# Routing weights computed inside their own step with tanh, their transposes moved to other PSUM banks, and the tensor queue reordered to match

A Trainium2 kernel in raw Bass, reviewed for correctness before it was run.

## The reference

~~~python
import numpy as np
import jax
import jax.numpy as jnp
def _softmax(x, axis=-1):
    return jax.nn.softmax(x, axis=axis)
def _gelu(x):
    return jax.nn.gelu(x, approximate=True)
def _silu(x):
    return jax.nn.silu(x)
def _sigmoid(x):
    return jax.nn.sigmoid(x)
def _layernorm(x, axis=-1, eps=1e-05):
    m = jnp.mean(x, axis=axis, keepdims=True)
    v = jnp.var(x, axis=axis, keepdims=True)
    return (x - m) / jnp.sqrt(v + eps)
def _scatter_add(tgt, idx, src, axis=0):
    return tgt.at[idx].add(src)
def _segment_sum(src, seg, n):
    return jax.ops.segment_sum(src, seg, n)
kernel_name = 'mk_adaln_d1_jaxref_r8_5c7f53'
def setup_inputs(seed: int=0):
    np.random.seed(seed)
    _w = jnp.asarray
    def _L0_attn_setup():
        import jax, jax.numpy as jnp
        import numpy as np
        D_MODEL = 128
        N_HEADS = 16
        D_HEAD = D_MODEL // N_HEADS
        WINDOW = 32
        key = jax.random.key(seed)
        ks = jax.random.split(key, 9)
        x = jax.random.normal(ks[0], (1, 512, D_MODEL), dtype=jnp.float32)
        s = 0.02
        params = {'q_w': jax.random.normal(ks[1], (D_MODEL, D_MODEL), jnp.float32) * s, 'q_b': jax.random.normal(ks[2], (D_MODEL,), jnp.float32) * s, 'k_w': jax.random.normal(ks[3], (D_MODEL, D_MODEL), jnp.float32) * s, 'k_b': jax.random.normal(ks[4], (D_MODEL,), jnp.float32) * s, 'v_w': jax.random.normal(ks[5], (D_MODEL, D_MODEL), jnp.float32) * s, 'v_b': jax.random.normal(ks[6], (D_MODEL,), jnp.float32) * s, 'o_w': jax.random.normal(ks[7], (D_MODEL, D_MODEL), jnp.float32) * s, 'o_b': jax.random.normal(ks[8], (D_MODEL,), jnp.float32) * s}
        return {'x': x, **params}
    _L0_attn_in = _L0_attn_setup()
    def _L0_ffn_setup():
        import jax, jax.numpy as jnp
        import numpy as np
        E, K, D = (8, 2, 128)
        B, S = (2, 512)
        def _layernorm(x, g, b, eps=1e-06):
            m = jnp.mean(x, axis=-1, keepdims=True)
            v = jnp.var(x, axis=-1, keepdims=True)
            return (x - m) * jax.lax.rsqrt(v + eps) * g + b
        key = jax.random.key(seed)
        ks = jax.random.split(key, 6)
        n = lambda k, shape, scale: jax.random.normal(k, shape, jnp.float32) * scale
        return {'x': n(ks[0], (B, S, D), 1.0), 'gate_w': n(ks[1], (D, E), 0.02), 'w1': n(ks[2], (E, D, 2 * D), 0.02), 'b1': jnp.zeros((E, 2 * D), jnp.float32), 'w2': n(ks[3], (E, 2 * D, D), 0.02), 'b2': jnp.zeros((E, D), jnp.float32), 'ln_g': jnp.ones((E, D), jnp.float32), 'ln_b': jnp.zeros((E, D), jnp.float32)}
    _L0_ffn_in = _L0_ffn_setup()
    _L0_c = _w((lambda *s: np.random.randn(*s).astype(np.float32) * 0.05)(2, 128))
    _L0_wmod = _w((lambda *s: np.random.randn(*s).astype(np.float32) * 0.05)(128, 6 * 128) * 128 ** (-0.5))
    _d = {'L0_attn_x': _L0_attn_in['x'], 'L0_attn_q_w': _L0_attn_in['q_w'], 'L0_attn_q_b': _L0_attn_in['q_b'], 'L0_attn_k_w': _L0_attn_in['k_w'], 'L0_attn_k_b': _L0_attn_in['k_b'], 'L0_attn_v_w': _L0_attn_in['v_w'], 'L0_attn_v_b': _L0_attn_in['v_b'], 'L0_attn_o_w': _L0_attn_in['o_w'], 'L0_attn_o_b': _L0_attn_in['o_b'], 'L0_ffn_gate_w': _L0_ffn_in['gate_w'], 'L0_ffn_w1': _L0_ffn_in['w1'], 'L0_ffn_b1': _L0_ffn_in['b1'], 'L0_ffn_w2': _L0_ffn_in['w2'], 'L0_ffn_b2': _L0_ffn_in['b2'], 'L0_ffn_ln_g': _L0_ffn_in['ln_g'], 'L0_ffn_ln_b': _L0_ffn_in['ln_b'], 'L0_c': _L0_c, 'L0_wmod': _L0_wmod}
    _x0 = _d['L0_attn_x']
    _d['L0_attn_x'] = jax.random.normal(jax.random.fold_in(jax.random.key(seed), 1), (2, 1024, 128), dtype=_x0.dtype)
    del _x0
    return _d
def reference(L0_attn_x, L0_attn_q_w, L0_attn_q_b, L0_attn_k_w, L0_attn_k_b, L0_attn_v_w, L0_attn_v_b, L0_attn_o_w, L0_attn_o_b, L0_ffn_gate_w, L0_ffn_w1, L0_ffn_b1, L0_ffn_w2, L0_ffn_b2, L0_ffn_ln_g, L0_ffn_ln_b, L0_c, L0_wmod):
    def _L0_attn_ref(x, q_w, q_b, k_w, k_b, v_w, v_b, o_w, o_b):
        import jax, jax.numpy as jnp
        import numpy as np
        D_MODEL = 128
        N_HEADS = 16
        D_HEAD = D_MODEL // N_HEADS
        WINDOW = 32
        B, S, D = x.shape
        scale = jnp.sqrt(jnp.float32(D_HEAD))
        q = (x @ q_w.T + q_b).reshape(B, S, N_HEADS, D_HEAD).transpose(0, 2, 1, 3)
        k = (x @ k_w.T + k_b).reshape(B, S, N_HEADS, D_HEAD).transpose(0, 2, 1, 3)
        v = (x @ v_w.T + v_b).reshape(B, S, N_HEADS, D_HEAD).transpose(0, 2, 1, 3)
        scores = jnp.einsum('bhqd,bhkd->bhqk', q, k) / scale
        idx = jnp.arange(S)
        row = idx[:, None]
        col = idx[None, :]
        masked = (col > row) | (row - col >= min(WINDOW, S))
        scores = jnp.where(masked[None, None], -jnp.inf, scores)
        attn = jax.nn.softmax(scores, axis=-1)
        attn = jnp.nan_to_num(attn, nan=0.0)
        out = jnp.einsum('bhqk,bhkd->bhqd', attn, v)
        out = out.transpose(0, 2, 1, 3).reshape(B, S, D)
        return out @ o_w.T + o_b
    def _L0_ffn_ref(x, gate_w, w1, b1, w2, b2, ln_g, ln_b):
        import jax, jax.numpy as jnp
        import numpy as np
        E, K, D = (8, 2, 128)
        B, S = (2, 512)
        def _layernorm(x, g, b, eps=1e-06):
            m = jnp.mean(x, axis=-1, keepdims=True)
            v = jnp.var(x, axis=-1, keepdims=True)
            return (x - m) * jax.lax.rsqrt(v + eps) * g + b
        orig_shape = x.shape
        xt = x.reshape(-1, orig_shape[-1])
        scores = xt @ gate_w
        ew, ei = jax.lax.top_k(scores, K)
        ew = jax.nn.softmax(ew, axis=-1)
        mask = ei[None, :, :] == jnp.arange(E)[:, None, None]
        wE = jnp.sum(ew[None, :, :] * mask, axis=-1)
        h = jax.nn.gelu(jnp.einsum('td,edf->etf', xt, w1) + b1[:, None, :], approximate=False)
        o = jnp.einsum('etf,efd->etd', h, w2) + b2[:, None, :]
        y = _layernorm(xt[None, :, :] + o, ln_g[:, None, :], ln_b[:, None, :])
        out = jnp.einsum('et,etd->td', wE, y)
        return out.reshape(orig_shape)
    x = L0_attn_x
    mod = (_silu(L0_c) @ L0_wmod).reshape(L0_c.shape[0], 6, 1, -1)
    sa, ca, ga, sb, cb, gb = (mod[:, 0], mod[:, 1], mod[:, 2], mod[:, 3], mod[:, 4], mod[:, 5])
    ga = (2 * (ga >= 0) - 1) * jnp.maximum(jnp.abs(ga), 0.25)
    gb = (2 * (gb >= 0) - 1) * jnp.maximum(jnp.abs(gb), 0.25)
    h = _layernorm(x, axis=-1) * (1 + ca) + sa
    x = x + ga * _L0_attn_ref(h, L0_attn_q_w, L0_attn_q_b, L0_attn_k_w, L0_attn_k_b, L0_attn_v_w, L0_attn_v_b, L0_attn_o_w, L0_attn_o_b)
    h = _layernorm(x, axis=-1) * (1 + cb) + sb
    x = x + gb * _L0_ffn_ref(h, L0_ffn_gate_w, L0_ffn_w1, L0_ffn_b1, L0_ffn_w2, L0_ffn_b2, L0_ffn_ln_g, L0_ffn_ln_b)
    return x
_drawn_inputs = setup_inputs
def setup_inputs(seed=0):
    import zlib
    import numpy as np
    out = dict(_drawn_inputs(seed))
    spreads = {'L0_ffn_b1': (0.0, 0.8),
     'L0_ffn_b2': (0.0, 1.812),
     'L0_ffn_ln_g': (1.0, 0.2),
     'L0_ffn_ln_b': (0.0, 0.454)}
    factors = {'L0_attn_q_w': 8.0,
     'L0_attn_q_b': 8.0,
     'L0_attn_k_w': 8.0,
     'L0_attn_k_b': 64.0,
     'L0_attn_v_w': 8.0,
     'L0_attn_v_b': 8.0,
     'L0_attn_o_w': 8.0,
     'L0_attn_o_b': 8.0,
     'L0_ffn_w1': 8.0,
     'L0_ffn_w2': 7.571}
    for name, (base, spread) in spreads.items():
        noise = np.random.default_rng([zlib.crc32(name.encode()), seed]).standard_normal(out[name].shape)
        drawn = base * np.exp(spread * noise) if base else spread * noise
        out[name] = jnp.asarray(drawn.astype(out[name].dtype))
    for name, factor in factors.items():
        out[name] = (out[name] * factor).astype(out[name].dtype)
    return out
~~~

## The kernel before

This version passed the check below.

Parts that the change does not touch are left out, as marked.

~~~python
import numpy as np
import concourse.bass as bass
from concourse import mybir
from contextlib import ExitStack
BATCH, SEQ, D = 2, 1024, 128
HEADS, DH, WINDOW = 16, 8, 32
EXPERTS, FF = 8, 256
P = 128
STEP = 256
TILES = STEP // P
STEPS = BATCH * SEQ // STEP
PER_BATCH = SEQ // STEP
BLK = WINDOW
KEYS = 2 * BLK
NBLK = STEP // BLK
GROUPS, HG = 4, 4
GC = HG * DH
QUARTERS = GROUPS
PAIRS = NBLK // 2
UNITS = NBLK
ROW = BLK + SEQ
CH = FF // P
HALF = EXPERTS // 2
VP = DH + 1
LN1_EPS, LN2_EPS, FFN_EPS = 1e-5, 1e-5, 1e-6
def build(nc, t, out):
    fp32, f32r = mybir.dt.float32, mybir.dt.float32r
    bf16, fp16, u32 = mybir.dt.bfloat16, mybir.dt.float16, mybir.dt.uint32
    ALU = mybir.AluOpType
    ACT = mybir.ActivationFunctionType
    AX = mybir.AxisListType.X
    ctx = ExitStack()
    with ctx:
        def sb(name, shape, dt=fp32):
            return ctx.enter_context(nc.sbuf_tensor(name, shape, dt))
        def sem(name):
            return ctx.enter_context(nc.semaphore(name))
        X = sb("x_tokens", [P, STEPS * TILES, D])
        PACKS = {"mod": ((("cT", (BATCH,)), ("w_mod", (6, D))), P),
# ... lines 40 to 107 left out
        probT = sb("probT", [P, 2, PAIRS * P])
        rden = sb("rden", [P, NBLK * GROUPS])
        attn = sb("attn", [P, NBLK * GROUPS, DH])
        attnT = sb("attnT", [P, STEP])
        h2T = sb("h2T", [P, STEP])
        h2_hi = sb("h2_hi", [P, 2, STEP], f32r)
        h2_lo = sb("h2_lo", [P, 2, STEP], f32r)
        gsc = sb("gsc", [P, TILES, EXPERTS])
        gtop = sb("gtop", [P, TILES, 8])
        gidx = sb("gidx", [P, TILES, 8], u32)
        gidf = sb("gidf", [P, TILES, 2])
        gdif = sb("gdif", [P, TILES])
        gexp = sb("gexp", [P, TILES])
        gden = sb("gden", [P, TILES])
        gw = sb("gw", [P, TILES, 2])
        wsel = sb("wsel", [P, TILES, 2, EXPERTS])
        wexp = sb("wexp", [P, TILES, EXPERTS])
        wexpT = sb("wexpT", [P, STEP])
        hid = sb("hid", [P, EXPERTS, CH, STEP])
        zsq = sb("zsq", [P, 2, HALF * D])
        zss = sb("zss", [P, 2, HALF])
        zvar = sb("zvar", [P, 2, HALF])
        zrstd = sb("zrstd", [P, 2, HALF])
        zcoef = sb("zcoef", [P, 2, HALF])
        ypart = sb("ypart", [P, TILES, EXPERTS, D])
        yout = sb("yout", [P, TILES, D])
        def bank(name, shape=(P, 512), dt=fp32):
            return ctx.enter_context(nc.psum_tensor(name, list(shape), dt))
        S = [bank("score0"), bank("score1"), bank("score2"), bank("score3")]
        U = [bank("turns0"), bank("turns1")]
# ... lines 138 to 145 left out
        set_vec, set_b2, set_att, silu_s = sem("set_vec"), sem("set_b2"), sem("set_att"), sem("silu_s")
        w1_hi_s, w1_lo_s, w2_s, lng_s, gates_s = sem("w1_hi_s"), sem("w1_lo_s"), sem("w2_s"), sem("lng_s"), sem("gates_s")
        v_front, v_att, v_ffn = sem("v_front"), sem("v_att"), sem("v_ffn")
        p_front, p_att, p_ffn = sem("p_front"), sem("p_att"), sem("p_ffn")
        stats1, rstd1_s, xn1_s, xT_s = sem("stats1"), sem("rstd1_s"), sem("xn1_s"), sem("xT_s")
        hT_s, k_proj, k_ready = sem("hT_s"), sem("k_proj"), sem("k_ready")
        q_proj, q_ready, v_proj, v_ready = sem("q_proj"), sem("q_ready"), sem("v_proj"), sem("v_ready")
        scored, shifted, exped = sem("scored"), sem("shifted"), sem("exped")
        p_turned, p_out, pv_done = sem("p_turned"), sem("p_out"), sem("pv_done")
        attn_ready, o_done, x1_s = sem("attn_ready"), sem("o_done"), sem("x1_s")
        stats2, rstd2_s, xn2_s, x2T_s = sem("stats2"), sem("rstd2_s"), sem("xn2_s"), sem("x2T_s")
        h2_s, h2T_s = sem("h2_s"), sem("h2T_s")
        gate_done, g_out, gdif_s, gexp_s, wexp_s = sem("gate_done"), sem("g_out"), sem("gdif_s"), sem("gexp_s"), sem("wexp_s")
        wT_done, wT_out, lnb_done, lnb_out = sem("wT_done"), sem("wT_out"), sem("lnb_done"), sem("lnb_out")
        up_done, gelu_s, z_done, sq_s = sem("up_done"), sem("gelu_s"), sem("z_done"), sem("sq_s")
        ss_s, coef_s, u_done, y_s = sem("ss_s"), sem("coef_s"), sem("u_done"), sem("y_s")
        stored, b_o_s, xb_s = sem("stored"), sem("b_o_s"), sem("xb_s")
        bias_o, bias_o_s = sem("bias_o"), sem("bias_o_s")
        ss_act = sem("ss_act")
        y_last = sem("y_last")
        w2_mean_s = sem("w2_mean_s")
        mask_s, set_idle = sem("mask_s"), sem("set_idle")
        block = ctx.enter_context(nc.Block())
        def bc(ap, dim, n):
            return ap.unsqueeze(dim).to_broadcast([*ap.shape[:dim], n, *ap.shape[dim:]])
        def z_bank(f, q):
            return S[q] if f == STEPS - 1 and q > 1 else zB[q % 2]
        def here(n):
            return n // PER_BATCH, n % PER_BATCH * STEP
        def by_key(ap):
            return ap.rearrange("p (u k) -> p u k", k=KEYS)
        def steps(front, body):
            front(0)
            for i in range(STEPS + 1):
                body(i, i < STEPS, i > 0, i + 1 < STEPS)
        class Chain:
            def __init__(self, eng, s):
                self.eng, self.s, self.n = eng, s, 0
            def link(self, ins):
                self.n += 1
                ins.then_inc(self.s, 1)
                self.eng.wait_ge(self.s, self.n)
        F_LOADS = [(b2, "b2"), (ln_b, "ln_b")]
        ALL_F = 16 * (len(F_LOADS) + 1)
# ... lines 190 to 194 left out
        def _(sp):
# ... lines 196 to 216 left out
            for f in range(STEPS):
# ... lines 218 to 220 left out
                sp.dma_start(out_view[:, TILES * f:TILES * (f + 1), :], yout[:, :, :]).then_inc(stored, 16)
            sp.wait_ge(stored, 16 * STEPS)
        @block.gpsimd
        def _(pool):
# ... lines 225 to 236 left out
            g.memset(ln_bG[:, :, :], 0.0)
            g.memset(wexpT[:, :], 0.0).then_inc(pad_s, 1)
            pool.wait_ge(pad_s, 1)
            for half in range(2):
# ... lines 241 to 247 left out
            def add_b_o(n):
# ... lines 249 to 251 left out
                xs = X[:, TILES * n:TILES * (n + 1), :]
                g.tensor_tensor(xs, xs, bc(b_oG[:, n // PER_BATCH, :], 1, TILES), ALU.add).then_inc(xb_s, 1)
            def coefficients(f, q):
                half, tt, b = q // 2, q % 2, q % 2
# ... lines 256 to 263 left out
                cf.link(g.tensor_tensor(zrstd[:, b, :], zvar[:, b, :], mhalf[:, 0:HALF], ALU.pow))
                pool.wait_ge(wexp_s, f + 1)
                if 4 * f + q - 1 > 0:
                    pool.wait_ge(u_done, 4 * f + q - 1)
                g.tensor_tensor(zcoef[:, b, :], zrstd[:, b, :], wexp[:, tt, half * HALF:(half + 1) * HALF],
                                ALU.mult).then_inc(coef_s, 1)
            def add_experts(f, q):
                half, tt = q // 2, q % 2
                at = half * HALF
                pool.wait_ge(u_done, 4 * f + q + 1)
                for n in (2, 1):
                    cf.link(g.tensor_tensor(ypart[:, tt, at:at + n, :], ypart[:, tt, at:at + n, :],
                                            ypart[:, tt, at + n:at + 2 * n, :], ALU.add))
                if half == 1:
                    cf.link(g.tensor_tensor(ypart[:, tt, 0, :], ypart[:, tt, 0, :], ypart[:, tt, at, :], ALU.add))
                    pool.wait_ge(lnb_out, f + 1)
                    if tt == 0:
                        if f > 0:
# ... lines 282 to 303 left out
            def gated_ln(b):
# ... lines 305 to 307 left out
                g.tensor_tensor(ln_gG[:, b, :, :], ln_g[:, :, :], bc(gates[:, b, 1, :], 1, EXPERTS), ALU.mult)
                g.tensor_tensor(ln_bG[0:EXPERTS, b, :], ln_b[:, :], gates[0:EXPERTS, b, 1, :], ALU.mult).then_inc(lng_s, 1)
            def front(n):
                rstd_front(n)
# ... lines 312 to 314 left out
                set_w2()
            def body(i, att, ffn, nxt):
                n, f = i + 1, i - 1
                if nxt and i > 0:
# ... lines 319 to 348 left out
        def _(act):
            a = nc.scalar
            act.wait_ge(loaded_mod, 16)
            act.wait_ge(set_pool, 1)
            a.activation(silu_den[:, :], cT[:, :], ACT.Exp, scale=-1.0).then_inc(set_act, 1)
            def take_hT(n):
                act.wait_ge(xT_s, n + 1)
                b, at = here(n)
                a.activation(hT[:, b, at + BLK:at + BLK + STEP], U[0][:, 0:STEP], ACT.Identity, bias=modT[:, 0, b:b + 1],
                             scale=modT[:, 1, b:b + 1]).then_inc(hT_s, 1)
            def take_k(n):
                act.wait_ge(k_proj, n + 1)
                b, at = here(n)
                a.activation(kT[:, b, at + BLK:at + BLK + STEP], U[1][:, 0:STEP], ACT.Identity,
                             bias=b_qk[:, 1:2]).then_inc(k_ready, 1)
            def take_v(n):
                act.wait_ge(v_proj, n + 1)
                if n == 0:
                    act.wait_ge(set_pool, 4)
                if n > 1:
                    act.wait_ge(pv_done, 4 * n - 4)
                for half in range(2):
                    rows = slice(half * KEYS, (half + 1) * KEYS)
# ... lines 372 to 374 left out
            def exp(i, s):
                act.wait_ge(shifted, 4 * i + s + 1)
                if 4 * i + s - 3 > 0:
                    act.wait_ge(p_turned, 4 * i + s - 3)
                a.activation(prob[:, s, :], sdif[:, s, :], ACT.Exp, scale=float(DH) ** -0.5).then_inc(exped, 1)
            def take_probT(i, s):
                act.wait_ge(p_turned, 4 * i + s + 1)
                if 4 * i + s - 1 > 0:
                    act.wait_ge(pv_done, 4 * i + s - 1)
                a.activation(probT[:, s % 2, :], S[s][:, :], ACT.Copy).then_inc(p_out, 1)
            def square(f, q):
                act.wait_ge(z_done, 4 * f + q + 1)
                if f > 0:
                    act.wait_ge(ss_s, 2 * f)
                a.activation(zsq[:, q % 2, :], z_bank(f, q)[:, :], ACT.Square).then_inc(sq_s, 1)
            def exp_weight(f):
                act.wait_ge(gdif_s, f + 1)
                a.activation(gexp[:, :], gdif[:, :], ACT.Exp).then_inc(gexp_s, 1)
            def square_sum(f, q):
                act.wait_ge(z_done, 4 * f + q + 1)
                if 4 * f + q - 1 > 0:
                    act.wait_ge(coef_s, 4 * f + q - 1)
                for e in range(HALF):
                    last = a.activation(zsq[:, q % 2, e * D:(e + 1) * D], z_bank(f, q)[:, e * D:(e + 1) * D], ACT.Square,
                                        accum_out=zss[:, q % 2, e:e + 1])
                last.then_inc(ss_act, 1)
            def gelu_table():
                a.activation(table[:, :], one[:, :], ACT.Gelu)
            def gelu(i, e):
                act.wait_ge(up_done, 8 * i + e + 1)
                if e == 0:
                    if i > 0:
                        act.wait_ge(z_done, 4 * i)
                for c in range(CH):
                    last = a.activation(hid[:, e, c, :], U[(e + 1) % 2][:, c * STEP:(c + 1) * STEP], ACT.Gelu,
                                        bias=b1[:, e, c:c + 1])
                last.then_inc(gelu_s, 1)
            def front(n):
                act.wait_ge(set_att, 1)
                take_hT(n)
                take_k(n)
                take_v(n)
                act.wait_ge(loaded_ffn, 16)
                a.activation(ones_r[:, :], ones[:, :], ACT.Copy)
                a.activation(center_r[:, :], center[:, :], ACT.Copy)
                act.wait_ge(loaded_w1, 16)
                a.activation(w1_hi[:, :, :, :], w1[:, :, :, :], ACT.Copy).then_inc(w1_hi_s, 1)
            def body(i, att, ffn, nxt):
                n, f = i + 1, i - 1
                if i == STEPS:
                    exp_weight(f)
                    square_sum(f, 0)
                    square_sum(f, 1)
                    square_sum(f, 2)
                    square_sum(f, 3)
                if att:
                    exp(i, 0)
                if ffn and att:
                    exp_weight(f)
                if att:
                    exp(i, 1)
                    take_probT(i, 0)
                    exp(i, 2)
                if ffn and att:
                    square(f, 0)
                if att:
                    take_probT(i, 1)
                    exp(i, 3)
                    take_probT(i, 2)
                if nxt:
                    take_hT(n)
                if ffn and att:
# ... lines 447 to 451 left out
                if nxt:
                    take_v(n)
                if ffn and att:
                    square_sum(f, 2)
                if att:
                    gelu_table()
                if ffn and att:
                    square_sum(f, 3)
                if att:
                    gelu(i, 0)
                    gelu(i, 1)
                    gelu(i, 2)
                    gelu(i, 3)
                    gelu(i, 4)
                    gelu(i, 5)
                    gelu(i, 6)
                    gelu(i, 7)
            steps(front, body)
        @block.vector
        def _(dve):
            v = nc.vector
            pre = Chain(dve, set_vec)
            cn, ca, cf = Chain(dve, v_front), Chain(dve, v_att), Chain(dve, v_ffn)
            def split(hi, lo, src):
                pre.link(v.tensor_copy(hi, src))
# ... lines 477 to 489 left out
            def stats_front(n):
                dve.wait_ge(loaded_x if n == 0 else loaded_rest, 16)
                norm_stats(cn, TILES * n, mv1).then_inc(stats1, 1)
            def normed_front(n):
# ... lines 494 to 497 left out
            def mask_q(n):
# ... lines 499 to 504 left out
                last.then_inc(q_ready, 1)
            def shift(i, s):
                dve.wait_ge(scored, i + 1)
                sc = by_key(S[s][:, :])
                ca.link(v.reduce_max(smax[:, s % 2, :], sc, axis=AX))
                if 4 * i + s - 3 > 0:
                    dve.wait_ge(exped, 4 * i + s - 3)
                v.tensor_tensor(by_key(sdif[:, s, :]), sc, bc(smax[:, s % 2, :], 2, KEYS),
                                ALU.subtract).then_inc(shifted, 1)
            def take_pv(i):
                dve.wait_ge(pv_done, 4 * i + 4)
                pv = S[0][:, 0:NBLK * GROUPS * VP].rearrange("p (u v) -> p u v", v=VP)
                ca.link(v.reciprocal(rden[:, :], pv[:, :, DH]))
                ca.link(v.tensor_tensor(attn[:, :, :], pv[:, :, 0:DH], bc(rden[:, :], 2, DH), ALU.mult))
            def weights(f):
                dve.wait_ge(gexp_s, f + 1)
                cf.link(v.tensor_scalar(gden[:, :], gexp[:, :], 1.0, None, ALU.add))
                cf.link(v.reciprocal(gw[:, :, 0], gden[:, :]))
                cf.link(v.tensor_tensor(gw[:, :, 1], gexp[:, :], gw[:, :, 0], ALU.mult))
                for tt in range(TILES):
                    for j in range(2):
                        last = v.tensor_scalar(wsel[:, tt, j, :], iota[:, :], gidf[:, tt, j:j + 1],
                                               gw[:, tt, j:j + 1], ALU.is_equal, ALU.mult)
                cf.link(last)
                if f > 0:
                    dve.wait_ge(coef_s, 4 * f)
                if f > 0:
                    dve.wait_ge(wT_done, f)
                v.tensor_tensor(wexp[:, :, :], wsel[:, :, 0, :], wsel[:, :, 1, :], ALU.add).then_inc(wexp_s, 1)
            def weights_T(f):
                dve.wait_ge(wT_done, f + 1)
                if f > 0:
                    dve.wait_ge(lnb_done, f)
                if f == 0:
                    dve.wait_ge(pad_s, 1)
                v.tensor_copy(wexpT[0:EXPERTS, :], U[1][0:EXPERTS, 0:STEP]).then_inc(wT_out, 1)
            def add_ln_b(f):
                dve.wait_ge(lnb_done, f + 1)
                xs = X[:, TILES * f:TILES * (f + 1), :]
                v.tensor_tensor(xs, xs, U[1][:, STEP:2 * STEP].rearrange("p (a d) -> p a d", d=D), ALU.add).then_inc(lnb_out, 1)
            def zsum(f, q):
                dve.wait_ge(sq_s, 2 * f + q + 1)
                if 4 * f + q - 1 > 0:
                    dve.wait_ge(coef_s, 4 * f + q - 1)
                v.reduce_sum(zss[:, q % 2, :], zsq[:, q % 2, :].rearrange("p (e d) -> p e d", d=D),
                             axis=AX).then_inc(ss_s, 1)
            def scale(f, q, part=None):
                half, tt, b = q // 2, q % 2, f // PER_BATCH
                dve.wait_ge(coef_s, 4 * f + q + 1)
                if q == 0:
# ... lines 555 to 562 left out
                if part != 0:
                    last.then_inc(u_done, 1)
            def add_experts(f, q):
                half, tt = q // 2, q % 2
                at = half * HALF
                dve.wait_ge(u_done, 4 * f + q + 1)
                for n in (2, 1):
                    cf.link(v.tensor_tensor(ypart[:, tt, at:at + n, :], ypart[:, tt, at:at + n, :],
                                            ypart[:, tt, at + n:at + 2 * n, :], ALU.add))
                if half == 1:
                    cf.link(v.tensor_tensor(ypart[:, tt, 0, :], ypart[:, tt, 0, :], ypart[:, tt, at, :], ALU.add))
                    dve.wait_ge(stored, 16 * f)
                    v.tensor_tensor(yout[:, tt, :], ypart[:, tt, 0, :], X[:, TILES * f + tt, :],
                                    ALU.add).then_inc(y_s, 1)
            def take_gate(i):
                dve.wait_ge(gate_done, i + 1)
                v.tensor_copy(gsc[:, :, :], U[0][:, 0:TILES * EXPERTS].rearrange("p (a e) -> p a e", e=EXPERTS)
                              ).then_inc(g_out, 1)
            def top_two(i):
                dve.wait_ge(g_out, i + 1)
                for tt in range(TILES):
                    last = v.max(gtop[:, tt, :], gsc[:, tt, :])
                ca.link(last)
                for tt in range(TILES):
                    last = v.max_index(gidx[:, tt, :], gtop[:, tt, :], gsc[:, tt, :])
                ca.link(last)
                v.tensor_copy(gidf[:, :, :], gidx[:, :, 0:2])
                if i > 0:
                    dve.wait_ge(gexp_s, i)
                v.tensor_tensor(gdif[:, :], gtop[:, :, 1], gtop[:, :, 0], ALU.subtract).then_inc(gdif_s, 1)
            def turn_attn(i):
                if i > 0:
                    dve.wait_ge(o_done, i)
                v.transpose(attnT[:, :], attn[:, :, :].rearrange("p n d -> p (n d)")).then_inc(attn_ready, 1)
            def add_attn(i):
                dve.wait_ge(o_done, i + 1)
                dve.wait_ge(xb_s, i + 1)
                xs = X[:, TILES * i:TILES * (i + 1), :]
                v.tensor_tensor(xs, xs, S[1][:, 0:STEP].rearrange("p (a d) -> p a d", d=D), ALU.add).then_inc(x1_s, 1)
                dve.wait_ge(x1_s, i + 1)
                norm_stats(ca, TILES * i, mv2).then_inc(stats2, 1)
            def normed_second(i):
                dve.wait_ge(rstd2_s, i + 1)
# ... lines 606 to 608 left out
            def take_h2T(i):
                b = i // PER_BATCH
                dve.wait_ge(x2T_s, i + 1)
                v.tensor_scalar(h2T[:, :], U[1][:, 0:STEP], modT[:, 3, b:b + 1],
                                modT[:, 2, b:b + 1], ALU.mult, ALU.add).then_inc(h2T_s, 1)
                dve.wait_ge(h2T_s, i + 1)
                ca.link(v.tensor_copy(h2_hi[:, i % 2, :], h2T[:, :]))
# ... lines 616 to 621 left out
            pre.link(v.reciprocal(silu_den[:, :], silu_den[:, :]))
            v.tensor_tensor(silu[:, :], cT[:, :], silu_den[:, :], ALU.mult).then_inc(silu_s, 1)
            stats_front(0)
            normed_front(0)
            dve.wait_ge(set_pe, 2)
            mod_ps = S[0][:, 0:4 * BATCH].rearrange("p (j b) -> p j b", b=BATCH)
            v.tensor_scalar(modT[:, 0:4:2, :], mod_ps[:, 0:4:2, :], 0.0, None, ALU.add)
            v.tensor_scalar(modT[:, 1:4:2, :], mod_ps[:, 1:4:2, :], 1.0, None, ALU.add).then_inc(set_att, 1)
            dve.wait_ge(set_att, 1)
            def set_masks():
# ... lines 632 to 639 left out
            def set_gates():
                pre.link(v.tensor_tensor(gates[:, :, :, :], gate_ps, gates[:, :, :, :], ALU.max))
                v.scalar_tensor_tensor(gates[:, :, :, :].rearrange(flat), gate_sign[:, :, :, :].rearrange(flat),
                                       -1.0, gates[:, :, :, :].rearrange(flat), ALU.add, ALU.mult).then_inc(gates_s, 1)
            def gated_w_o():
                dve.wait_ge(gates_s, 1)
                v.tensor_tensor(w_oG[:, :, :], bc(w_o[:, :], 1, BATCH), gates[:, :, 0, :], ALU.mult)
            def gated_b_o():
                dve.wait_ge(bias_o_s, 1)
                v.tensor_tensor(b_oG[:, :, :], bc(b_o[:, :], 1, BATCH), gates[:, :, 0, :], ALU.mult).then_inc(b_o_s, 1)
            def sum_b_o():
                dve.wait_ge(loaded_bo, 16)
                dve.wait_ge(bias_o, 1)
                v.tensor_tensor(b_o[:, :], b_o[:, :], zB[0][:, 0:D], ALU.add).then_inc(bias_o_s, 1)
            def set_ffn_bias():
                dve.wait_ge(loaded_f, ALL_F)
# ... lines 656 to 659 left out
            def set_w2_mean():
                dve.wait_ge(loaded_w2, 16)
                pre.link(v.reduce_sum(w2_mean[:, :], w2[:, :, :], axis=AX))
                v.tensor_scalar(w2_mean[:, :], w2_mean[:, :], 1.0 / D, None, ALU.mult).then_inc(w2_mean_s, 1)
            def front(n):
                set_masks()
# ... lines 666 to 672 left out
                stats_front(n + 1)
                shift(n, 0)
                shift(n, 1)
                normed_front(n + 1)
                shift(n, 2)
                shift(n, 3)
                set_w2_mean()
                set_ffn_bias()
            def body(i, att, ffn, nxt):
                n, f = i + 1, i - 1
                if ffn and att:
                    weights(f)
                    zsum(f, 0)
                    weights_T(f)
                if nxt and i > 0:
                    normed_front(n)
                if ffn and att:
                    add_ln_b(f)
                    scale(f, 0)
                    zsum(f, 1)
                if nxt:
                    mask_q(n)
                if ffn and att:
                    scale(f, 1)
                if att:
                    take_pv(i)
                    turn_attn(i)
                    add_attn(i)
                    normed_second(i)
                    take_h2T(i)
                if ffn and att:
                    scale(f, 2, 0)
                if att:
                    take_gate(i)
                if ffn and att:
                    scale(f, 2, 1)
                if att:
                    top_two(i)
                if ffn and att:
                    scale(f, 3)
                if i + 2 < STEPS:
                    stats_front(n + 1)
                if nxt:
                    for s in range(GROUPS):
                        shift(n, s)
                if i == STEPS:
                    weights(f)
                    weights_T(f)
                    scale(f, 0)
                    scale(f, 1)
                    add_ln_b(f)
                    scale(f, 2)
                    add_experts(f, 1)
                    scale(f, 3)
                    add_experts(f, 3)
            steps(front, body)
        @block.tensor
        def _(pe):
            mm, tr = nc.tensor.matmul, nc.tensor.transpose
            def three(outp, a_hi, a_lo, b_hi, b_lo):
                mm(outp, a_hi, b_hi, start=True, stop=False)
                mm(outp, a_hi, b_lo, start=False, stop=False)
                return mm(outp, a_lo, b_hi, start=False, stop=True)
# ... lines 736 to 738 left out
            def keep_warm_last(count):
                pe.wait_ge(gelu_s, 8 * (STEPS - 1))
                for _ in range(count):
                    mm(U[0][:, :], idle[:, 0:P], idle[:, :], start=True, stop=True)
# ... lines 743 to 754 left out
            last.then_inc(set_pe, 1)
            def turn_x(n):
                if n == 0:
                    pe.wait_ge(loaded_proj, 16)
                pe.wait_ge(xn1_s, n + 1)
                if 8 * n - 8 > 0:
                    pe.wait_ge(gelu_s, 8 * n - 8)
                for tt in range(TILES):
                    last = tr(U[0][:, tt * P:(tt + 1) * P], xn1[:, tt, :], ident[:, :])
                last.then_inc(xT_s, 1)
            def proj_k(n):
                pe.wait_ge(hT_s, n + 1)
                if n > 1:
                    pe.wait_ge(lnb_out, n - 1)
                b, at = here(n)
                mm(U[1][:, 0:STEP], w_qk[:, 1, :], hT[:, b, at + BLK:at + BLK + STEP], start=True,
                   stop=True).then_inc(k_proj, 1)
            def proj_q(n):
                pe.wait_ge(hT_s, n + 1)
                b, at = here(n)
                mm(U[0][:, 0:STEP], w_qk[:, 0, :], hT[:, b, at + BLK:at + BLK + STEP], start=True,
                   stop=True).then_inc(q_proj, 1)
            def proj_v(n):
# ... lines 778 to 785 left out
            def up(i, e):
# ... lines 787 to 790 left out
                if e == 1:
                    pe.wait_ge(g_out, i + 1)
                if e > 1:
                    pe.wait_ge(gelu_s, 8 * i + e - 1)
                for c in range(CH):
                    last = three(U[(e + 1) % 2][:, c * STEP:(c + 1) * STEP], w1_hi[:, e, c, :], w1_lo[:, e, c, :],
                                 h2_hi[:, i % 2, :], h2_lo[:, i % 2, :])
                last.then_inc(up_done, 1)
            def scores(i):
                pe.wait_ge(k_ready, i + 1)
                pe.wait_ge(q_ready, i + 1)
                if i > 0:
                    pe.wait_ge(x1_s, i)
                    pe.wait_ge(p_out, 4 * i)
                b, at = here(i)
# ... lines 806 to 836 left out
            def bias_of_v():
                pe.wait_ge(gates_s, 1)
                mm(zB[0][:, 0:D], b_v[:, :].to_broadcast([P, P]), w_o[:, :], start=True, stop=True).then_inc(bias_o, 1)
            def down(f, q, part):
                half, tt = q // 2, q % 2
# ... lines 842 to 849 left out
                if part == 1:
                    last.then_inc(z_done, 1)
            def down_start(f, q):
                if f == 0 and q == 0:
                    pe.wait_ge(bias_o_s, 1)
                    pe.wait_ge(w2_s, 4)
                    pe.wait_ge(b2_moved, 32)
                half, tt = q // 2, q % 2
                pe.wait_ge(gelu_s, 8 * f + HALF * (half + 1))
                if f == STEPS - 1 and q > 1:
                    pe.wait_ge(p_out, 4 * STEPS)
                else:
                    if 4 * f + q - 1 > 0:
                        pe.wait_ge(u_done, 4 * f + q - 1)
                bank, tok = z_bank(f, q), slice(tt * P, (tt + 1) * P)
                by_e = bank[:, :].rearrange("p (e d) -> p e d", d=D)
                mm(by_e, h2_hi[:, f % 2, tok], bc(center_r[:, :], 1, HALF), start=True, stop=False, skip_group_check=True)
                mm(by_e, h2_lo[:, f % 2, tok], bc(center_r[:, :], 1, HALF), start=False, stop=False, skip_group_check=True)
                mm(by_e, ones_r[:, :], b2_rows[:, half * HALF:(half + 1) * HALF, :], start=False, stop=False,
                   skip_group_check=True)
            def turn_weights(f):
                pe.wait_ge(wexp_s, f + 1)
                pe.wait_ge(gelu_s, 8 * f + 7)
                for tt in range(TILES):
                    last = tr(U[1][0:EXPERTS, tt * P:(tt + 1) * P], wexp[:, tt, :], ident[:, :])
                last.then_inc(wT_done, 1)
            def ln_b_sum(f):
                if f == 0 or f == PER_BATCH:
                    pe.wait_ge(lng_s, f // PER_BATCH + 1)
                pe.wait_ge(wT_out, f + 1)
                for tt in range(TILES):
                    last = mm(U[1][:, STEP + tt * D:STEP + (tt + 1) * D], wexpT[:, tt * P:(tt + 1) * P], ln_bG[:, f // PER_BATCH, :],
                              start=True, stop=True)
                last.then_inc(lnb_done, 1)
            def out_proj(i):
                pe.wait_ge(attn_ready, i + 1)
                for tt in range(TILES):
                    last = mm(S[1][:, tt * D:(tt + 1) * D], attnT[:, tt * P:(tt + 1) * P], w_oG[:, i // PER_BATCH, :],
                              start=True, stop=True)
                last.then_inc(o_done, 1)
            def turn_x2(i):
                pe.wait_ge(xn2_s, i + 1)
                if i + 1 < STEPS:
                    pe.wait_ge(v_ready, i + 2)
                else:
                    pe.wait_ge(lnb_out, i)
                for tt in range(TILES):
                    last = tr(U[1][:, tt * P:(tt + 1) * P], xn2[:, tt, :], ident[:, :])
                last.then_inc(x2T_s, 1)
            def gate(i):
                pe.wait_ge(h2T_s, i + 1)
                if i + 1 < STEPS:
                    pe.wait_ge(q_ready, i + 2)
                else:
                    pe.wait_ge(gelu_s, 8 * i)
                for tt in range(TILES):
                    last = mm(U[0][:, tt * EXPERTS:(tt + 1) * EXPERTS], h2T[:, tt * P:(tt + 1) * P], w_gate[:, :],
                              start=True, stop=True)
                last.then_inc(gate_done, 1)
            def front(n):
                turn_x(n)
# ... lines 911 to 918 left out
                pe.wait_ge(mask_s, 1)
                scores(n)
            def body(i, att, ffn, nxt):
                n, f = i + 1, i - 1
                if ffn and att:
                    down(f, 0, 0)
                    down(f, 0, 1)
                if i == 0:
                    keep_warm(8)
                if att:
                    turn(i, 0)
                if ffn and att:
                    down(f, 1, 0)
                if i == 0:
                    keep_warm(2)
                if att:
                    turn(i, 1)
                if ffn:
                    turn_weights(f)
                if i == STEPS:
                    down(f, 3, 0)
                    down(f, 3, 1)
                if i == 0:
                    keep_warm(2)
                if att:
                    values(i, 0)
                if i == STEPS - 1:
                    keep_warm_last(2)
                if att:
                    turn(i, 2)
                if ffn and att:
                    down(f, 1, 1)
                if nxt:
                    turn_x(n)
                if ffn:
                    ln_b_sum(f)
                if att:
                    values(i, 1)
                    turn(i, 3)
                    values(i, 2)
                if nxt:
                    proj_k(n)
                    proj_q(n)
                if ffn and att:
                    down(f, 2, 0)
                if att:
# ... lines 965 to 982 left out
                if nxt:
                    scores(n)
                if i == STEPS - 1:
                    keep_warm_last(4)
                if att:
                    gate(i)
                if att:
                    up(i, 0)
                    up(i, 1)
                    up(i, 2)
                    up(i, 3)
                    up(i, 4)
                if att:
                    up(i, 5)
                if i == STEPS - 1:
                    down(i, 0, 0)
                if att:
                    up(i, 6)
                if i == STEPS - 1:
                    down(i, 0, 1)
                if att:
                    up(i, 7)
                if i == STEPS - 1:
                    down(i, 1, 0)
                    down(i, 1, 1)
                    down(i, 2, 0)
                    down(i, 2, 1)
            steps(front, body)
def kernel(**inputs):
    import concourse.bacc as bacc
    from concourse.bass_utils import run_bass_kernel_spmd
    def a(name):
        return np.asarray(inputs["L0_" + name])
    order = np.arange(D).reshape(GROUPS, HG, DH).transpose(1, 0, 2).reshape(D)
    w_qk = np.stack([a("attn_q_w").T, a("attn_k_w").T], 1)
    b_qk = np.stack([a("attn_q_b"), a("attn_k_b")], 1)
# ... lines 1019 to 1021 left out
    masks = np.tile(np.stack([first, inner], 1), (GROUPS, 1, 1))
    f4 = np.float32
    arrays = {
# ... lines 1025 to 1027 left out
        "ident": np.eye(P, dtype=f4), "rep": np.tile(np.eye(BLK, dtype=f4), (GROUPS, HG)), "masks": masks.astype(f4),
# ... lines 1029 to 1046 left out
    dram = {name: nc.dram_tensor(f"in_{name}", x.shape, mybir.dt.from_np(x.dtype), kind="ExternalInput").ap()
            for name, x in arrays.items()}
    out = nc.dram_tensor("out_x", (BATCH, SEQ, D), mybir.dt.float32, kind="ExternalOutput").ap()
# ... lines 1050 to 1053 left out
~~~

## The change

The two routing weights of a step are now computed at the end of that step, hidden under its up-projections, instead of at the start of the next. The two-way softmax becomes `0.5 ± 0.5*tanh(d/2)`, evaluated between two Gelu calls, and the one-hot selection becomes two broadcast tensor operations. The weight transpose and the `ln_b` product leave `U[1]` for the idle z banks, or for `S[0]` and `S[1]` in the last step. This frees `U[1]`, removes waits on `lnb_out`, and lets the next step's `turn_x` be issued earlier.

~~~diff
--- before.py
+++ after.py
@@ -116,11 +116,11 @@
         gtop = sb("gtop", [P, TILES, 8])
         gidx = sb("gidx", [P, TILES, 8], u32)
         gidf = sb("gidf", [P, TILES, 2])
         gdif = sb("gdif", [P, TILES])
-        gexp = sb("gexp", [P, TILES])
-        gden = sb("gden", [P, TILES])
+        gtanh = sb("gtanh", [P, TILES])
         gw = sb("gw", [P, TILES, 2])
+        chosen = sb("chosen", [P, TILES, 2, EXPERTS])
         wsel = sb("wsel", [P, TILES, 2, EXPERTS])
         wexp = sb("wexp", [P, TILES, EXPERTS])
         wexpT = sb("wexpT", [P, STEP])
         hid = sb("hid", [P, EXPERTS, CH, STEP])
@@ -154,9 +154,9 @@
         p_turned, p_out, pv_done = sem("p_turned"), sem("p_out"), sem("pv_done")
         attn_ready, o_done, x1_s = sem("attn_ready"), sem("o_done"), sem("x1_s")
         stats2, rstd2_s, xn2_s, x2T_s = sem("stats2"), sem("rstd2_s"), sem("xn2_s"), sem("x2T_s")
         h2_s, h2T_s = sem("h2_s"), sem("h2T_s")
-        gate_done, g_out, gdif_s, gexp_s, wexp_s = sem("gate_done"), sem("g_out"), sem("gdif_s"), sem("gexp_s"), sem("wexp_s")
+        gate_done, g_out, gdif_s, gtanh_s, wexp_s = sem("gate_done"), sem("g_out"), sem("gdif_s"), sem("gtanh_s"), sem("wexp_s")
         wT_done, wT_out, lnb_done, lnb_out = sem("wT_done"), sem("wT_out"), sem("lnb_done"), sem("lnb_out")
         up_done, gelu_s, z_done, sq_s = sem("up_done"), sem("gelu_s"), sem("z_done"), sem("sq_s")
         ss_s, coef_s, u_done, y_s = sem("ss_s"), sem("coef_s"), sem("u_done"), sem("y_s")
         stored, b_o_s, xb_s = sem("stored"), sem("b_o_s"), sem("xb_s")
@@ -169,8 +169,10 @@
         def bc(ap, dim, n):
             return ap.unsqueeze(dim).to_broadcast([*ap.shape[:dim], n, *ap.shape[dim:]])
         def z_bank(f, q):
             return S[q] if f == STEPS - 1 and q > 1 else zB[q % 2]
+        def weight_banks(i):
+            return (S[0], S[1]) if i == STEPS - 1 else (zB[0], zB[1])
         def here(n):
             return n // PER_BATCH, n % PER_BATCH * STEP
         def by_key(ap):
             return ap.rearrange("p (u k) -> p u k", k=KEYS)
@@ -386,11 +388,11 @@
                 act.wait_ge(z_done, 4 * f + q + 1)
                 if f > 0:
                     act.wait_ge(ss_s, 2 * f)
                 a.activation(zsq[:, q % 2, :], z_bank(f, q)[:, :], ACT.Square).then_inc(sq_s, 1)
-            def exp_weight(f):
-                act.wait_ge(gdif_s, f + 1)
-                a.activation(gexp[:, :], gdif[:, :], ACT.Exp).then_inc(gexp_s, 1)
+            def tanh_weight(i):
+                act.wait_ge(gdif_s, i + 1)
+                a.activation(gtanh[:, :], gdif[:, :], ACT.Tanh, scale=0.5).then_inc(gtanh_s, 1)
             def square_sum(f, q):
                 act.wait_ge(z_done, 4 * f + q + 1)
                 if 4 * f + q - 1 > 0:
                     act.wait_ge(coef_s, 4 * f + q - 1)
@@ -421,17 +423,14 @@
                 a.activation(w1_hi[:, :, :, :], w1[:, :, :, :], ACT.Copy).then_inc(w1_hi_s, 1)
             def body(i, att, ffn, nxt):
                 n, f = i + 1, i - 1
                 if i == STEPS:
-                    exp_weight(f)
                     square_sum(f, 0)
                     square_sum(f, 1)
                     square_sum(f, 2)
                     square_sum(f, 3)
                 if att:
                     exp(i, 0)
-                if ffn and att:
-                    exp_weight(f)
                 if att:
                     exp(i, 1)
                     take_probT(i, 0)
                     exp(i, 2)
@@ -460,8 +459,9 @@
                 if att:
                     gelu(i, 0)
                     gelu(i, 1)
                     gelu(i, 2)
+                    tanh_weight(i)
                     gelu(i, 3)
                     gelu(i, 4)
                     gelu(i, 5)
                     gelu(i, 6)
@@ -516,17 +516,14 @@
                 pv = S[0][:, 0:NBLK * GROUPS * VP].rearrange("p (u v) -> p u v", v=VP)
                 ca.link(v.reciprocal(rden[:, :], pv[:, :, DH]))
                 ca.link(v.tensor_tensor(attn[:, :, :], pv[:, :, 0:DH], bc(rden[:, :], 2, DH), ALU.mult))
             def weights(f):
-                dve.wait_ge(gexp_s, f + 1)
-                cf.link(v.tensor_scalar(gden[:, :], gexp[:, :], 1.0, None, ALU.add))
-                cf.link(v.reciprocal(gw[:, :, 0], gden[:, :]))
-                cf.link(v.tensor_tensor(gw[:, :, 1], gexp[:, :], gw[:, :, 0], ALU.mult))
-                for tt in range(TILES):
-                    for j in range(2):
-                        last = v.tensor_scalar(wsel[:, tt, j, :], iota[:, :], gidf[:, tt, j:j + 1],
-                                               gw[:, tt, j:j + 1], ALU.is_equal, ALU.mult)
-                cf.link(last)
+                dve.wait_ge(gtanh_s, f + 1)
+                cf.link(v.tensor_tensor(chosen[:, :, :, :], bc(bc(iota[:, :], 1, 2), 1, TILES),
+                                        bc(gidf[:, :, :], 3, EXPERTS), ALU.is_equal))
+                v.tensor_scalar(gw[:, :, 0], gtanh[:, :], -0.5, 0.5, ALU.mult, ALU.add)
+                cf.link(v.tensor_scalar(gw[:, :, 1], gtanh[:, :], 0.5, 0.5, ALU.mult, ALU.add))
+                cf.link(v.tensor_tensor(wsel[:, :, :, :], chosen[:, :, :, :], bc(gw[:, :, :], 3, EXPERTS), ALU.mult))
                 if f > 0:
                     dve.wait_ge(coef_s, 4 * f)
                 if f > 0:
                     dve.wait_ge(wT_done, f)
@@ -536,13 +533,13 @@
                 if f > 0:
                     dve.wait_ge(lnb_done, f)
                 if f == 0:
                     dve.wait_ge(pad_s, 1)
-                v.tensor_copy(wexpT[0:EXPERTS, :], U[1][0:EXPERTS, 0:STEP]).then_inc(wT_out, 1)
+                v.tensor_copy(wexpT[0:EXPERTS, :], weight_banks(f)[0][0:EXPERTS, 0:STEP]).then_inc(wT_out, 1)
             def add_ln_b(f):
                 dve.wait_ge(lnb_done, f + 1)
                 xs = X[:, TILES * f:TILES * (f + 1), :]
-                v.tensor_tensor(xs, xs, U[1][:, STEP:2 * STEP].rearrange("p (a d) -> p a d", d=D), ALU.add).then_inc(lnb_out, 1)
+                v.tensor_tensor(xs, xs, weight_banks(f)[1][:, 0:STEP].rearrange("p (a d) -> p a d", d=D), ALU.add).then_inc(lnb_out, 1)
             def zsum(f, q):
                 dve.wait_ge(sq_s, 2 * f + q + 1)
                 if 4 * f + q - 1 > 0:
                     dve.wait_ge(coef_s, 4 * f + q - 1)
@@ -585,11 +582,11 @@
                 ca.link(last)
                 for tt in range(TILES):
                     last = v.max_index(gidx[:, tt, :], gtop[:, tt, :], gsc[:, tt, :])
                 ca.link(last)
-                v.tensor_copy(gidf[:, :, :], gidx[:, :, 0:2])
+                ca.link(v.tensor_copy(gidf[:, :, :], gidx[:, :, 0:2]))
                 if i > 0:
-                    dve.wait_ge(gexp_s, i)
+                    dve.wait_ge(gtanh_s, i)
                 v.tensor_tensor(gdif[:, :], gtop[:, :, 1], gtop[:, :, 0], ALU.subtract).then_inc(gdif_s, 1)
             def turn_attn(i):
                 if i > 0:
                     dve.wait_ge(o_done, i)
@@ -680,15 +677,12 @@
                 set_ffn_bias()
             def body(i, att, ffn, nxt):
                 n, f = i + 1, i - 1
                 if ffn and att:
-                    weights(f)
                     zsum(f, 0)
-                    weights_T(f)
                 if nxt and i > 0:
                     normed_front(n)
                 if ffn and att:
-                    add_ln_b(f)
                     scale(f, 0)
                     zsum(f, 1)
                 if nxt:
                     mask_q(n)
@@ -709,19 +703,25 @@
                 if att:
                     top_two(i)
                 if ffn and att:
                     scale(f, 3)
+                if att:
+                    weights(i)
                 if i + 2 < STEPS:
                     stats_front(n + 1)
+                if att:
+                    weights_T(i)
                 if nxt:
-                    for s in range(GROUPS):
-                        shift(n, s)
+                    shift(n, 0)
+                    shift(n, 1)
+                if att:
+                    add_ln_b(i)
+                if nxt:
+                    shift(n, 2)
+                    shift(n, 3)
                 if i == STEPS:
-                    weights(f)
-                    weights_T(f)
                     scale(f, 0)
                     scale(f, 1)
-                    add_ln_b(f)
                     scale(f, 2)
                     add_experts(f, 1)
                     scale(f, 3)
                     add_experts(f, 3)
@@ -763,10 +763,8 @@
                     last = tr(U[0][:, tt * P:(tt + 1) * P], xn1[:, tt, :], ident[:, :])
                 last.then_inc(xT_s, 1)
             def proj_k(n):
                 pe.wait_ge(hT_s, n + 1)
-                if n > 1:
-                    pe.wait_ge(lnb_out, n - 1)
                 b, at = here(n)
                 mm(U[1][:, 0:STEP], w_qk[:, 1, :], hT[:, b, at + BLK:at + BLK + STEP], start=True,
                    stop=True).then_inc(k_proj, 1)
             def proj_q(n):
@@ -855,8 +853,12 @@
                     pe.wait_ge(w2_s, 4)
                     pe.wait_ge(b2_moved, 32)
                 half, tt = q // 2, q % 2
                 pe.wait_ge(gelu_s, 8 * f + HALF * (half + 1))
+                if f < STEPS - 1 and q == 0:
+                    pe.wait_ge(wT_out, f + 1)
+                if f < STEPS - 1 and q == 1:
+                    pe.wait_ge(lnb_out, f + 1)
                 if f == STEPS - 1 and q > 1:
                     pe.wait_ge(p_out, 4 * STEPS)
                 else:
                     if 4 * f + q - 1 > 0:
@@ -868,18 +870,25 @@
                 mm(by_e, ones_r[:, :], b2_rows[:, half * HALF:(half + 1) * HALF, :], start=False, stop=False,
                    skip_group_check=True)
             def turn_weights(f):
                 pe.wait_ge(wexp_s, f + 1)
-                pe.wait_ge(gelu_s, 8 * f + 7)
+                if f == STEPS - 1:
+                    pe.wait_ge(x1_s, f + 1)
+                elif f > 0:
+                    pe.wait_ge(u_done, 4 * f - 1)
+                else:
+                    pe.wait_ge(bias_o_s, 1)
                 for tt in range(TILES):
-                    last = tr(U[1][0:EXPERTS, tt * P:(tt + 1) * P], wexp[:, tt, :], ident[:, :])
+                    last = tr(weight_banks(f)[0][0:EXPERTS, tt * P:(tt + 1) * P], wexp[:, tt, :], ident[:, :])
                 last.then_inc(wT_done, 1)
             def ln_b_sum(f):
                 if f == 0 or f == PER_BATCH:
                     pe.wait_ge(lng_s, f // PER_BATCH + 1)
                 pe.wait_ge(wT_out, f + 1)
+                if 0 < f < STEPS - 1:
+                    pe.wait_ge(u_done, 4 * f)
                 for tt in range(TILES):
-                    last = mm(U[1][:, STEP + tt * D:STEP + (tt + 1) * D], wexpT[:, tt * P:(tt + 1) * P], ln_bG[:, f // PER_BATCH, :],
+                    last = mm(weight_banks(f)[1][:, tt * D:(tt + 1) * D], wexpT[:, tt * P:(tt + 1) * P], ln_bG[:, f // PER_BATCH, :],
                               start=True, stop=True)
                 last.then_inc(lnb_done, 1)
             def out_proj(i):
                 pe.wait_ge(attn_ready, i + 1)
@@ -890,10 +899,8 @@
             def turn_x2(i):
                 pe.wait_ge(xn2_s, i + 1)
                 if i + 1 < STEPS:
                     pe.wait_ge(v_ready, i + 2)
-                else:
-                    pe.wait_ge(lnb_out, i)
                 for tt in range(TILES):
                     last = tr(U[1][:, tt * P:(tt + 1) * P], xn2[:, tt, :], ident[:, :])
                 last.then_inc(x2T_s, 1)
             def gate(i):
@@ -924,18 +931,18 @@
                     down(f, 0, 0)
                     down(f, 0, 1)
                 if i == 0:
                     keep_warm(8)
+                if nxt and i > 0:
+                    turn_x(n)
                 if att:
                     turn(i, 0)
                 if ffn and att:
                     down(f, 1, 0)
                 if i == 0:
                     keep_warm(2)
                 if att:
                     turn(i, 1)
-                if ffn:
-                    turn_weights(f)
                 if i == STEPS:
                     down(f, 3, 0)
                     down(f, 3, 1)
                 if i == 0:
@@ -947,12 +954,10 @@
                 if att:
                     turn(i, 2)
                 if ffn and att:
                     down(f, 1, 1)
-                if nxt:
+                if nxt and i == 0:
                     turn_x(n)
-                if ffn:
-                    ln_b_sum(f)
                 if att:
                     values(i, 1)
                     turn(i, 3)
                     values(i, 2)
@@ -991,19 +996,26 @@
                     up(i, 1)
                     up(i, 2)
                     up(i, 3)
                     up(i, 4)
+                    if i < STEPS - 1:
+                        turn_weights(i)
                 if att:
                     up(i, 5)
                 if i == STEPS - 1:
                     down(i, 0, 0)
                 if att:
                     up(i, 6)
+                    if i == STEPS - 1:
+                        turn_weights(i)
+                    else:
+                        ln_b_sum(i)
                 if i == STEPS - 1:
                     down(i, 0, 1)
                 if att:
                     up(i, 7)
                 if i == STEPS - 1:
+                    ln_b_sum(i)
                     down(i, 1, 0)
                     down(i, 1, 1)
                     down(i, 2, 0)
                     down(i, 2, 1)
~~~

## The check

The check is the build for the chip, then a run in the instruction-level simulator with its race detector on. The run must end, and the outputs must be finite and agree with the reference within bounds. The ways it can end:

A. it passes
B. a data race: two accesses to the same memory (SBUF, PSUM or DRAM) that nothing orders, a PSUM bank conflict among them
C. a semaphore race: a wait that different increments can meet, or an increment or clear that is not ordered with a wait and can change what the wait sees
D. deadlock or hang: instructions wait on each other for ever, whether the build finds the cycle, the simulator stops, or the run times out
E. NaN or inf turns up in an output or on the way
F. wrong values: finite, but they differ from the reference by more than the check allows
G. a read of memory that was never written or still holds another tile's data, or an access out of bounds
H. the build refuses the kernel: no space, an operand or instruction that the hardware rules do not allow, or a check of the builder such as low-precision accumulation
I. the chip stops the program with an error

## The review, before the run

**Queue order (highest risk).** `turn_x(n)` for `i > 0` moves on the tensor queue from after `turn(i, 2)` to before `turn(i, 0)`. The Trainium skill's architecture page says each engine runs its own instruction stream and meets the others only through semaphores. Every wait in front of `turn(i, 0)` therefore also delays everything that depends on that turn.

Trip `i = 1` (`n = 2`, `f = 0`):
- PE: after `down(0,0,*)`, `turn_x(2)` executes `pe.wait_ge(xn1_s, n + 1)`, which needs 3. `normed_front(0)` and `normed_front(1)` ran before the loop body and give 2. The third comes from `normed_front(2)` in DVE body 1.
- DVE: body 1 runs `zsum(0, 0)` first and `normed_front(n)` second. `zsum` executes `dve.wait_ge(sq_s, 2 * f + q + 1)`, which needs 1. Only `square` increments `sq_s`.
- ACT: body 1 runs `exp(1,0)`, `exp(1,1)`, `take_probT(1,0)`, `exp(1,2)`, then `square(0,0)`. `take_probT(1,0)` executes `act.wait_ge(p_turned, 4 * i + s + 1)`, which needs 5. Body 0 supplies 4, one per `turn`.
- The fifth `p_turned` is `turn(1,0)`, queued on PE behind `turn_x(2)`.

The cycle is `turn_x(2)` → `normed_front(2)` → `zsum(0,0)` → `square(0,0)` → `take_probT(1,0)` → `turn(1,0)` → `turn_x(2)`. No other increment of `xn1_s`, `sq_s` or `p_turned` appears in the code shown, and the waits fix their counts at one per call. In the old order `turn(i,0)` preceded `turn_x`, so the chain was open. This place deserves the least trust.

**z banks, f < 7.** `turn_weights(f)` overwrites `zB[0]` after `u_done, 4 * f - 1`, which is `scale(f-1,2)`, the last reader. `ln_b_sum(f)` overwrites `zB[1]` after `u_done, 4 * f`, which is `scale(f-1,3)`. The next `down_start` waits for `wT_out, f + 1` or `lnb_out, f + 1`. For `f = 0`, `bias_o_s` covers the `sum_b_o` read. Safe.

**S banks, f = 7.** `x1_s, f + 1` follows `take_pv` and the `add_attn` read, and no later scores arrive. z uses `S[2]` and `S[3]`. Safe.

**U banks.** `proj_k` loses its `lnb_out` wait. `hT_s` comes from ACT after `gelu(i-1,6)`, so the last read of `U[1]` is ordered. `turn_x` still waits for `gelu_s, 8 * n - 8` before overwriting `U[0]`. Safe.

**Small tiles.** `gidf` is now linked before `chosen` reads it. `gdif` is rewritten only after `gtanh_s, i`. `gtanh` is rewritten after `gdif_s`, which follows `weights(i-1)` in DVE order. `wexp` waits for `coef_s, 4 * f` and `wT_done, f`. `wexpT` waits for `lnb_done, f`. Safe.

**Other new waits.** `tanh_weight(i)` sits after `gelu(i,2)`. `turn_weights(i)` sits after `up(i,4)`, which needs only `gelu(i,2)`, so this placement does not block itself. `ln_b_sum(0)` and `ln_b_sum(4)` now need `lng_s` one body earlier. The pool call site of `gated_ln` is not shown, so a second stall there cannot be excluded.

**Shapes and numerics.** The `iota` broadcast is `[P,2,2,8]`, as is `bc(gidf, 3, EXPERTS)`. A four-dimensional `tensor_tensor` already exists on `gates`. With `d = top1 - top0`, `0.5 - 0.5*tanh(d/2)` equals `1/(1+exp(d))`, and the two weights sum to one. The skill's ScalarE page lists tanh with a 4 ULP budget against 400 for exp.

**X.** `add_ln_b(i)` follows `normed_second(i)` on the same engine, with the wait for `x2T_s, i + 1` in `take_h2T(i)` between them, which follows `xn2_s` from `normed_second(i)`, and the pool's final add waits for `lnb_out`. Safe.

Chances: A 4%, B 2%, C 1%, D 90%, E 0.5%, F 1%, G 0.5%, H 1%, I 0%.

Forecast: D

## The result

The version deadlocked.

~~~text
DeadlockException: Deadlock detected!
simulate(): machine quiescent with 8 timeline(s) still parked — deadlock:
  core 0 I-145: parked on SemWait { wait: SyncWait { sync_type: semaphore, id: 171, ant_name: Some("ss_s"), wait_mode: sem_ge_imm, wait_value: Some(1), wait_reg: None }, receive_overhead_ns: 35 }
  core 0 I-1474: parked on SemWait { wait: SyncWait { sync_type: semaphore, id: 170, ant_name: Some("sq_s"), wait_mode: sem_ge_imm, wait_value: Some(1), wait_reg: None }, receive_overhead_ns: 7 }
  core 0 I-1476: parked on DeviceAcquire { device: Engine { engine: DVE, component: WAIT_STAGE }, role: OTHER, parts: DeviceParts { mask: 65535, mode: 0 } }
  core 0 I-147: parked on DeviceAcquire { device: Engine { engine: Pool, component: WAIT_STAGE }, role: OTHER, parts: DeviceParts { mask: 65535, mode: 0 } }
  core 0 I-149: parked on DeviceAcquire { device: Engine { engine: Pool, component: WAIT_STAGE }, role: OTHER, parts: DeviceParts { mask: 65535, mode: 0 } }
  core 0 I-2649: parked on SemWait { wait: SyncWait { sync_type: semaphore, id: 134, ant_name: Some("xn1_s"), wait_mode: sem_ge_imm, wait_value: Some(3), wait_reg: None }, receive_overhead_ns: 12 }
  core 0 I-70: parked on SemWait { wait: SyncWait { sync_type: semaphore, id: 174, ant_name: Some("y_s"), wait_mode: sem_ge_imm, wait_value: Some(1), wait_reg: None }, receive_overhead_ns: 0 }
  core 0 I-753: parked on SemWait { wait: SyncWait { sync_type: semaphore, id: 146, ant_name: Some("p_turned"), wait_mode: sem_ge_imm, wait_value: Some(5), wait_reg: None }, receive_overhead_ns: 4 }
  Core 0: PE waits for DVE, DVE waits for ACT, ACT waits for PE.
  Core 0: PE is stuck at I-2649 (EventSemaphore, just before kernel.py:763): xn1_s (Sem134) is 2 and must be >= 3. DVE I-1478 (TensorScalarPtr, kernel.py:487) would add 1, but comes 3 instructions after I-1474, where DVE is stuck; 5 more instructions would add to it.
  Core 0: DVE is stuck at I-1474 (TensorReduce, kernel.py:546): sq_s (Sem170) is 0 and must be >= 1. ACT I-759 (Activation, kernel.py:391) would add 1, but comes 4 instructions after I-753, where ACT is stuck; 13 more instructions would add to it.
  Core 0: ACT is stuck at I-753 (EventSemaphore, just before kernel.py:386): p_turned (Sem146) is 4 and must be >= 5. PE I-2656 (Matmult, kernel.py:822) would add 1, but comes 6 instructions after I-2649, where PE is stuck; 27 more instructions would add to it.
[cut]
~~~

## The repair

A later version passed the same check. Against the failing version:

~~~diff
--- before.py
+++ after.py
@@ -671,22 +671,22 @@
                 shift(n, 0)
                 shift(n, 1)
                 normed_front(n + 1)
                 shift(n, 2)
                 shift(n, 3)
                 set_w2_mean()
                 set_ffn_bias()
             def body(i, att, ffn, nxt):
                 n, f = i + 1, i - 1
-                if ffn and att:
-                    zsum(f, 0)
                 if nxt and i > 0:
                     normed_front(n)
+                if ffn and att:
+                    zsum(f, 0)
                 if ffn and att:
                     scale(f, 0)
                     zsum(f, 1)
                 if nxt:
                     mask_q(n)
                 if ffn and att:
                     scale(f, 1)
                 if att:
                     take_pv(i)
~~~

## Why

The message points to trip `i = 1`, because `xn1_s` must reach 3 and `turn_x` asks for `n + 1`, so `n = 2`. The counts agree. `xn1_s` has 1 + 5 additions left, for `n = 2` to 7. `p_turned` has 1 + 27 left, four turns in each of trips 1 to 7. `sq_s` has 1 + 13 left, two squares in each of those seven trips.

Code order of the three queues in trip 1, from the changed code:
- PE: `down(0,0,*)`, then `turn_x(2)`, then `turn(1,0)`.
- DVE: `zsum(0,0)`, then `normed_front(2)`.
- ACT: `exp(1,0)`, `exp(1,1)`, `take_probT(1,0)`, `exp(1,2)`, then `square(0,0)`.

PE stops first in its list at `pe.wait_ge(xn1_s, n + 1)`. Only `normed_front(2)` can bring the third count, since `normed_front(0)` and `normed_front(1)` gave two. `normed_front(2)` stands behind `zsum(0,0)`.

DVE stops at `dve.wait_ge(sq_s, 2 * f + q + 1)`, which needs 1. Its increment is in `square(0,0)`, which stands behind `take_probT(1,0)`.

ACT stops at `act.wait_ge(p_turned, 4 * i + s + 1)`, which needs 5. Trip 0 gave 4. The fifth comes from `turn(1,0)`, which stands behind the PE wait.

The tool states the same: "PE waits for DVE, DVE waits for ACT, ACT waits for PE." The waits on `ss_s` and `y_s` are downstream: `ss_s` is incremented by `zsum`, the call where DVE is stuck.

The cause is the new placement `if nxt and i > 0: turn_x(n)` ahead of `turn(i, 0)` on PE, while `zsum(f, 0)` stayed ahead of `normed_front(n)` on DVE. Before the change `turn(i, 0)` preceded `turn_x`, so `square(f, 0)` and `zsum(f, 0)` could run without the later `turn_x`. In trip 0 there is no `ffn`, and `turn_x` keeps its old place, so trip 1 is the first that can close the cycle.

The repair moves `normed_front(n)` in front of `zsum(f, 0)` on DVE. The third `xn1_s` no longer depends on `sq_s`, so `turn_x(2)` gets its input, `turn(1,0)` is reached, and the ACT and DVE waits follow. That cuts the DVE link of the cycle. No wait value or semaphore is altered, and the new order passed the check with its race detector on, so it is a cure and not a way to quiet the check. The early `turn_x` stays. The second `if ffn and att:` around `scale` is only left over from the move.

The tanh weights, `weight_banks`, the linked `gidf` copy and the new waits in `down_start` have no part in the deadlock, and the repair leaves them alone.

The diff offers another repair: placing `turn_x(n)` after `turn(i, 0)` on PE. `p_turned` would then reach 5 before the PE wait, so this cycle would be open (not run).

The body of `normed_front` and the pool's call to `rstd_front` inside the loop are in lines left out. That nothing there closes a second cycle rests on the later version's pass.

## On a chip

The same cycle would hang a chip: each engine would wait on a semaphore that only a later instruction of another stuck engine raises, and nothing else can raise it. This rests on the queue order in the code and on the Trainium skill's page on debugging hangs, which names an unsatisfiable set of semaphore waits as a cause of kernel hangs; no chip run is shown.

## The review in hindsight

The review was right, and named all three links with the same semaphore values the tool later printed: 3 for `xn1_s`, 1 for `sq_s` and 5 for `p_turned`. The deciding step was to write out each engine's order for trip `i = 1` and then to ask which instruction raises each count: "`turn_x(2)` → `normed_front(2)` → `zsum(0,0)` → `square(0,0)` → `take_probT(1,0)` → `turn(1,0)` → `turn_x(2)`". It also explained why the old order was safe, which separated the moved line from the many other edits.

Its open suspicion, a second stall because `ln_b_sum` needs `lng_s` one body earlier, did not come true: the later version passed with only the DVE order changed.

## What to carry to other kernels

When a call moves earlier in one engine's queue, list everything it now stands in front of, and check that none of it is needed to satisfy the wait the moved call carries. Do this with real counts on the first trip where all branches are active, since trip 0 can lack the parts that close the cycle. If the moved wait is fed by another engine, that engine's producer may have to move earlier too, ahead of work that depends on the overtaken instructions.
